# A change to a kernel

A Trainium2 kernel in raw Bass. Each change is traced through the code before it is run; then its result is given, and at the end why.

## The inputs

The reference program's inputs, by name, type and shape:

~~~text
L0_attn_inp: float32 [4, 2048, 512]
L0_attn_W_in: float32 [512, 2048]
L0_attn_conv_w: float32 [4, 1, 1024]
L0_attn_conv_b: float32 [1024]
L0_attn_W_x: float32 [1024, 32]
L0_attn_W_dt: float32 [1024, 1024]
L0_attn_b_dt: float32 [1024]
L0_attn_W_out: float32 [1024, 512]
L0_attn_A: float32 [1024, 16]
L0_attn_D: float32 [1024]
L0_ffn_W_r: float32 [512, 512]
L0_ffn_W_k: float32 [512, 512]
L0_ffn_W_v: float32 [512, 512]
L0_ffn_mu_r: float32 [512]
L0_ffn_mu_k: float32 [512]
~~~

## The kernel

This version passes the check below. Parts that the changes do not touch are left out, as marked.

~~~python
from contextlib import ExitStack
import concourse.bass as bass
from concourse import mybir
F32 = mybir.dt.float32
F32R = mybir.dt.float32r
ALU = mybir.AluOpType
ACT = mybir.ActivationFunctionType
P = 128
BATCH, SEQ, DM = 4, 2048, 512
DI, DS, KC = 1024, 16, 4
EPS = 1e-5
NB = DM // P
ND = DI // P
PAD_L, PAD_R = 1, 2
FT = 512
FJ = FT // P
FC = SEQ // FT
NX = FC
T = 256
TJ = T // P
TH = T + PAD_L + PAD_R
MC = SEQ // T
SG = 4
SD = 2
NG = DS // SG
NU = NG * ND
NC = 4
NH = 8
NM = 4
NL = 4
NA = 3
NP = 3
ROW = SEQ + PAD_L + PAD_R
def ffn_phase(nc, name, x_in, w_r, w_k, w_v, mu_r, mu_k, out, ahead, hT_pad=None):
# ... lines 35 to 37 left out
    with ExitStack() as ctx:
        def sb(n, shape, dt=F32):
            return ctx.enter_context(nc.sbuf_tensor(f"{name}_{n}", shape, dt))
        def sem(n):
            return ctx.enter_context(nc.semaphore(f"{name}_{n}"))
        ident = sb("ident", [P, P])
# ... lines 44 to 75 left out
        ps_kr = [ctx.enter_context(nc.psum_tensor(f"{name}_ps_kr{n}", [P, 512], F32)) for n in range(2)]
        ps_v = [ctx.enter_context(nc.psum_tensor(f"{name}_ps_v{n}", [P, 512], F32)) for n in range(FJ)]
        ps_t = [ctx.enter_context(nc.psum_tensor(f"{name}_ps_t{n}", [P, 512], F32)) for n in range(2)]
# ... lines 79 to 125 left out
        W_ORDER = (1, 0, 2)
        def groups(nth, of=range(NB)):
            return [(NB * nth + o, W_ORDER[nth], o) for o in of]
        def over_chunks(eng, prologue, body):
            if prologue:
                prologue()
            with eng.Fori(0, BATCH - 1) as b:
                for c in range(FC):
                    body(b, c, FC * b + c, 0)
            for c in range(FC):
                body(BATCH - 1, c, FC * (BATCH - 1) + c, FC - c)
        def norms_before_2(i, left):
            return 2 * i + 3 - {1: 2, 2: 1}.get(left, 0)
# ... lines 139 to 199 left out
            def power(which, k):
                pool.wait_ge(s_ve, k + 1)
                nc.gpsimd.tensor_tensor(rstd[:, which], ve[:, which], half[:, :], ALU.pow).then_inc(s_rs, 1)
            def shift(i, slot):
                pool.wait_ge(s_tc, NB * (i + 1))
                pool.wait_ge(s_prev, i + 1)
                pool.wait_ge(s_xr, i)
                nc.gpsimd.tensor_tensor(dsh[:, :, :], xhT[:, slot, :, 1:FT + 1], xhT[:, slot, :, 0:FT],
                                        ALU.subtract).then_inc(s_dsh, 1)
            def first_shift():
                pool.wait_ge(s_prev, 1)
                for f in range(NB):
                    pool.wait_ge(s_tc, f + 1)
                    nc.gpsimd.tensor_tensor(dsh[:, f, :], xhT[:, 0, f, 1:FT + 1], xhT[:, 0, f, 0:FT],
                                            ALU.subtract).then_inc(s_dsh0, 1)
            def prologue():
                power(0, 0)
                first_shift()
                power(0, 1)
                shift(1, 1)
                power(0, 2)
            def body(b, c, i, left):
                if left == 0 or left > 2:
                    shift(i + 2, c % 2)
                if mixer:
                    power(1, norms_before_2(i, left))
                if left == 0 or left > 3:
                    power(0, norms_before_2(i, left) + 1 if mixer else i + 3)
            over_chunks(pool, prologue, body)
        @block.scalar
        def _(act):
            def copy_weights(nth, of=range(NB)):
                for g, n, o in groups(nth, of):
                    act.wait_ge(s_wt, g + 1)
                    nc.scalar.activation(w_hi[:, n, o, :], ps_t[o % 2][:, :], ACT.Copy).then_inc(s_wh, 1)
            def first_high_xk():
                for f in range(NB):
                    act.wait_ge(s_mk, f + 1)
                    nc.scalar.activation(xk_hi[:, f, :], mix[:, f, :], ACT.Copy).then_inc(s_hi0, 1)
            def copy_xhT(i, slot, seq_start):
                if not (isinstance(i, int) and i < 2):
                    act.wait_ge(s_xr, i - 1)
                if seq_start:
                    nc.scalar.activation(xhT[:, slot, :, 0], ident[:, 0:NB], ACT.Copy, scale=0.0).then_inc(s_prev, 1)
                else:
                    act.wait_ge(s_tc, NB * i)
                    nc.scalar.activation(xhT[:, slot, :, 0], xhT[:, 1 - slot, :, FT], ACT.Copy).then_inc(s_prev, 1)
                for f in range(NB):
                    act.wait_ge(s_t, NB * i + f + 1)
                    nc.scalar.activation(xhT[:, slot, f, 1:FT + 1], ps_t[f % 2][:, :], ACT.Copy).then_inc(s_tc, 1)
            def high_xk(i):
                if not (isinstance(i, int) and i == 0):
                    act.wait_ge(s_kr, 2 * NB * i - NB)
                act.wait_ge(s_mk, NB * (i + 1))
                nc.scalar.activation(xk_hi[:, :, :], mix[:, :, :], ACT.Copy).then_inc(s_hi, 1)
            def high_xr(i):
                if not (isinstance(i, int) and i == 0):
                    act.wait_ge(s_kr, 2 * NB * i)
                act.wait_ge(s_mr, NB * (i + 1))
                nc.scalar.activation(xr_hi[:, :, :], mix[:, :, :], ACT.Copy).then_inc(s_hi, 1)
            def copy_k(i, tiles=range(NB)):
                for d in tiles:
                    act.wait_ge(s_kr, 2 * NB * i + d + 1)
                    nc.scalar.activation(ka[:, d, :], ps_kr[d % 2][:, :], ACT.Relu).then_inc(s_kre, 1)
                    act.wait_ge(s_kre, 2 * NB * i + d + 1)
                    nc.scalar.activation(ka[:, d, :], ka[:, d, :], ACT.Square).then_inc(s_sq, 1)
                    act.wait_ge(s_sq, NB * i + d + 1)
                    nc.scalar.activation(ka_hi[:, d, :], ka[:, d, :], ACT.Copy).then_inc(s_relu, 1)
            def copy_r(i, tiles):
                if not (isinstance(i, int) and i == 0):
                    act.wait_ge(s_x1, FJ * i)
                for j in tiles:
                    act.wait_ge(s_kr, 2 * NB * i + NB + j + 1)
                    nc.scalar.activation(rt[:, j, :], ps_kr[j % 2][:, :], ACT.Tanh, scale=0.5).then_inc(s_kre, 1)
            def second_norm(i, c):
                act.wait_ge(s_nb, i + 1)
                for j in range(FJ):
                    nc.scalar.activation(h2[:, j, :], x[c][:, j, :], ACT.Identity, bias=shift2[:, j:j + 1],
                                         scale=rstd[:, 1, j:j + 1]).then_inc(s_h2, 1)
            def add_second_norm(i, c):
                for j in range(FJ):
                    ins = nc.scalar.activation(x[c][:, j, :], x[c][:, j, :], ACT.Identity, bias=shift2[:, j:j + 1],
                                               scale=gain2[:, j:j + 1])
                ins.then_inc(s_xs, 1)
            def copy_h2T(i, blocks):
                for f in blocks:
                    act.wait_ge(s_t2, NB * i + f + 1)
                    nc.scalar.activation(h2T[:, f, 0:FT], ps_t[f % 2][:, :], ACT.Copy).then_inc(s_t2c, 1)
            def prologue():
                act.wait_ge(s_id, 3)
                copy_weights(0)
                copy_xhT(0, 0, True)
                first_high_xk()
                copy_weights(1, range(2))
                high_xr(0)
                copy_k(0, range(2))
                copy_weights(1, range(2, NB))
                copy_k(0, range(2, NB))
                copy_weights(2)
                copy_xhT(1, 1, False)
                high_xk(1)
                copy_r(0, range(FJ))
                high_xr(1)
# ... lines 303 to 328 left out
        def _(dve):
            V = nc.vector
            def moments(src, j):
                V.bn_stats(out=stats[:, j, :], in_=src[:, j, :]).then_inc(s_st, 1)
            def statistics(which, k):
                st = 2 * FJ * k
                dve.wait_ge(s_st, st + FJ)
                V.memset(mark[:, :], 0.0)
                for j in range(FJ):
                    V.bn_aggr(out=mv[:, which, j, :], in_=stats[:, j, :]).then_inc(s_st, 1)
                dve.wait_ge(s_st, st + 2 * FJ)
                V.tensor_scalar(ve[:, which], mv[:, which, :, 1], EPS, None, ALU.add).then_inc(s_ve, 1)
                dve.wait_ge(s_rs, k + 1)
            def norm(which, src, dst, k, done, before):
                for j in range(FJ):
                    moments(src, j)
                statistics(which, k)
                before()
                for j in range(FJ):
                    V.tensor_scalar(dst[:, j, :], src[:, j, :], mv[:, which, j, 0:1], rstd[:, which, j:j + 1],
                                    ALU.subtract, ALU.mult).then_inc(done, 1)
            def norm1(i, slot, k, nth):
                dve.wait_ge(s_x[slot], 16 * nth)
                def free():
                    if not (isinstance(i, int) and i == 0):
                        dve.wait_ge(s_t, NB * i)
                norm(0, x[slot], hx, k, s_hx, free)
            def mixed(i, slot, n, lo, hi, done, low):
# ... lines 357 to 364 left out
                for f in range(NB):
                    V.scalar_tensor_tensor(out=mix[:, f, :], in0=dsh[:, f, :], scalar=mu[:, n, f:f + 1],
                                           in1=xhT[:, slot, f, 0:FT], op0=ALU.mult, op1=ALU.add).then_inc(done, 1)
                dve.wait_ge(s_hi, 2 * i + 1 - n)
                V.tensor_tensor(lo[:, :, :], mix[:, :, :], hi[:, :, :].bitcast(F32), ALU.subtract).then_inc(low, 1)
            def mixed_k(i, slot):
                mixed(i, slot, 1, xk_lo, xk_hi, s_mk, s_xk)
            def mixed_r(i, slot):
                mixed(i, slot, 0, xr_lo, xr_hi, s_mr, s_xr)
            def split_k(i):
                for d in range(NB):
                    dve.wait_ge(s_relu, NB * i + d + 1)
                    V.tensor_tensor(ka_lo[:, d, :], ka[:, d, :], ka_hi[:, d, :].bitcast(F32),
                                    ALU.subtract).then_inc(s_ka, 1)
            def centre(half):
                for c in range(2 * half, 2 * half + 2):
                    dve.wait_ge(s_mean, c + 1)
                    for f in range(NB):
                        w = ahead.w_in[:, f, 512 * c:512 * (c + 1)]
                        ins = V.tensor_tensor(w, w, ps_kr[c % 2][:, :], ALU.subtract)
                    ins.then_inc(s_cen, 1)
            def split_weights(nth, of=range(NB)):
                for g, n, o in groups(nth, of):
                    dve.wait_ge(s_wh, g + 1)
                    V.tensor_tensor(w_lo[:, n, o, :], ps_t[o % 2][:, :], w_hi[:, n, o, :].bitcast(F32),
                                    ALU.subtract).then_inc(s_wc, 1)
            def first_mixed_k():
                dve.wait_ge(s_mu, 2 * 16)
                for f in range(NB):
                    dve.wait_ge(s_dsh0, f + 1)
                    V.scalar_tensor_tensor(out=mix[:, f, :], in0=dsh[:, f, :], scalar=mu[:, 1, f:f + 1],
                                           in1=xhT[:, 0, f, 0:FT], op0=ALU.mult, op1=ALU.add).then_inc(s_mk, 1)
                for f in range(NB):
                    dve.wait_ge(s_hi0, f + 1)
                    ins = V.tensor_tensor(xk_lo[:, f, :], mix[:, f, :], xk_hi[:, f, :].bitcast(F32), ALU.subtract)
                ins.then_inc(s_xk, 1)
# ... lines 401 to 412 left out
            def body(b, c, i, left):
                if mixer and left == 1:
                    centre(0)
                for j in range(FJ):
                    dve.wait_ge(s_v, FJ * i + j + 1)
                    dve.wait_ge(s_kre, 2 * NB * i + NB + j + 1)
                    V.scalar_tensor_tensor(out=rt[:, j, :], in0=rt[:, j, :], scalar=1.0, in1=ps_v[j][:, :],
                                           op0=ALU.add, op1=ALU.mult).then_inc(s_vt, 1)
                    dve.wait_ge(s_vt, FJ * i + j + 1)
                    V.scalar_tensor_tensor(out=x[c][:, j, :], in0=rt[:, j, :], scalar=0.25, in1=x[c][:, j, :],
                                           op0=ALU.mult, op1=ALU.add).then_inc(s_x1, 1)
                    if mixer:
                        dve.wait_ge(s_x1, FJ * i + j + 1)
                        moments(x[c], j)
                if mixer:
# ... lines 428 to 430 left out
                    V.scalar_tensor_tensor(out=shift2[:, :], in0=mv[:, 1, :, 0], scalar=-1.0, in1=rstd[:, 1],
                                           op0=ALU.mult, op1=ALU.mult)
                    V.tensor_scalar(gain2[:, :], rstd[:, 1], 1.0, None, ALU.add).then_inc(s_nb, 1)
                if mixer and left == 1:
                    centre(1)
# ... lines 436 to 446 left out
        def _(pe):
            M = nc.tensor
            def turn_weights(nth, of=range(NB)):
                for g, n, c in groups(nth, of):
                    if c == 0:
                        pe.wait_ge(s_w[n], 16)
                    if c >= 2 or nth == 2:
                        pe.wait_ge(s_wc, g - 1)
                    elif nth == 1:
                        pe.wait_ge(s_tc, NB - 1 + c)
                    for o in range(NB):
                        ins = M.transpose(ps_t[c % 2][:, o * P:(o + 1) * P],
                                          w_nat[n][:, o, c * P:(c + 1) * P], ident[:, :])
                    ins.then_inc(s_wt, 1)
            def turn(i, src, ready, done, copied_before, blocks=range(NB)):
                pe.wait_ge(ready, FJ * (i + 1))
                for f in blocks:
                    copied_before(f)
                    for j in range(FJ):
                        ins = M.transpose(ps_t[f % 2][:, j * P:(j + 1) * P], src[:, j, f * P:(f + 1) * P], ident[:, :])
                    ins.then_inc(done, 1)
            def turn1(i):
                def bank(f):
                    if f >= 2:
                        pe.wait_ge(s_tc, NB * i + f - 1)
                    elif isinstance(i, int) and i < 2:
                        pe.wait_ge(s_wc, (2 * i + 1) * NB - 1 + f)
                    elif mixer and not (isinstance(i, int) and i < 3):
                        pe.wait_ge(s_t2c, NB * (i - 2))
                    else:
                        pe.wait_ge(s_tc, NB * i)
                turn(i, hx, s_hx, s_t, bank)
            def turn2(i, blocks=range(NB)):
                def bank(f):
                    if f >= 2:
                        pe.wait_ge(s_t2c, NB * i + f - 1)
                    elif isinstance(i, int) and i >= BATCH * FC - 2:
                        pe.wait_ge(s_tc, NB * BATCH * FC)
                        if i == BATCH * FC - 1:
                            pe.wait_ge(s_t2c, NB * i)
                    else:
                        pe.wait_ge(s_tc, NB * (i + 3))
                turn(i, h2, s_h2, s_t2, bank, blocks)
            def bank_free(n, first):
                if not (first and n < 2):
                    pe.wait_ge(s_kre, n - 1)
            def split_product(ps, terms):
                last = len(terms) - 1
                for n, (a_hi, a_lo, b_hi, b_lo) in enumerate(terms):
                    M.matmul(ps, a_hi, b_lo, start=(n == 0), stop=False)
                    M.matmul(ps, a_hi, b_hi, start=False, stop=False)
                    ins = M.matmul(ps, a_lo, b_hi, start=False, stop=(n == last))
                return ins
            def k_products(i, tiles=range(NB)):
                pe.wait_ge(s_xk, i + 1)
                for d in tiles:
                    bank_free(2 * NB * i + d, isinstance(i, int) and i == 0 and d < 2)
                    o = slice(d * P, (d + 1) * P)
                    ins = split_product(ps_kr[d % 2][:, :], [
                        (w_hi[:, 1, f, o], w_lo[:, 1, f, o], xk_hi[:, f, :], xk_lo[:, f, :]) for f in range(NB)])
                    ins.then_inc(s_kr, 1)
            def r_products(i, tiles=range(FJ)):
                pe.wait_ge(s_xr, i + 1)
                for j in tiles:
                    bank_free(2 * NB * i + NB + j, False)
                    t = slice(j * P, (j + 1) * P)
                    ins = split_product(ps_kr[j % 2][:, :], [
                        (xr_hi[:, f, t], xr_lo[:, f, t], w_hi[:, 0, f, :], w_lo[:, 0, f, :]) for f in range(NB)])
                    ins.then_inc(s_kr, 1)
            def v_products(i, c):
                pe.wait_ge(s_ka, NB * (i + 1))
                if c == 0:
                    pe.wait_ge(s_xk, i + 2)
                else:
                    pe.wait_ge(s_vt, FJ * i)
                for j in range(FJ):
                    t = slice(j * P, (j + 1) * P)
                    ins = split_product(ps_v[j][:, :], [
                        (ka_hi[:, d, t], ka_lo[:, d, t], w_hi[:, 2, d, :], w_lo[:, 2, d, :]) for d in range(NB)])
                    ins.then_inc(s_v, 1)
            def prologue():
                pe.wait_ge(s_id, 3)
                turn_weights(0)
                turn1(0)
                turn_weights(1, range(2))
                k_products(0, range(2))
                turn_weights(1, range(2, NB))
                k_products(0, range(2, NB))
                turn_weights(2)
                turn1(1)
                r_products(0)
            def w_in_means(half):
                for c in range(2 * half, 2 * half + 2):
                    if half:
                        pe.wait_ge(s_cen, c - 1)
                    for f in range(NB):
                        ins = M.matmul(ps_kr[c % 2][:, :], mean_w[:, :], ahead.w_in[:, f, 512 * c:512 * (c + 1)],
                                       start=(f == 0), stop=(f == NB - 1))
                    ins.then_inc(s_mean, 1)
# ... lines 546 to 566 left out
def bcast(ap, n):
    return ap.unsqueeze(1).to_broadcast([ap.shape[0], n, ap.shape[1]])
def mixer_phase(nc, hT_pad, xs_in, ahead, w_dt, w_out, w_k, mu_r, mu_k, bc_dram, out):
    xs_v = xs_in.rearrange("b (c j p) d -> (b c) p j d", c=MC, p=P)
    out_v = out.rearrange("b (c j p) d -> (b c) p j d", c=MC, p=P)
    LAST = BATCH * MC - 1
    with ExitStack() as ctx:
        def sb(n, shape):
            return ctx.enter_context(nc.sbuf_tensor(f"mx_{n}", shape, F32))
        def sem(n):
            return ctx.enter_context(nc.semaphore(f"mx_{n}"))
        ident = sb("ident", [P, P])
# ... lines 579 to 581 left out
        cw, cb, bdt, d_sb, a_sb = ahead.cw, ahead.cb, ahead.bdt, ahead.d, ahead.a
# ... lines 583 to 593 left out
        hc = sb("hc", [P, NC, SD, T])
        hp = sb("hp", [P, NH, SG - SD, T])
        xo = sb("xo", [P, TJ, DM])
        ps_y = [ctx.enter_context(nc.psum_tensor(f"mx_ps_y{n}", [P, 512], F32)) for n in range(2)]
        ps_da = [ctx.enter_context(nc.psum_tensor(f"mx_ps_da{n}", [P, SD, T], F32)) for n in range(NA)]
        ps_m = [ctx.enter_context(nc.psum_tensor(f"mx_ps_m{n}", [P, 512], F32)) for n in range(NP)]
# ... lines 600 to 612 left out
        s_u = sem("u_ready")
# ... lines 614 to 622 left out
        s_du = sem("du_ready")
        s_m1 = sem("dbu_ready")
        s_da = sem("da_ready")
        s_sc = sem("scanned")
        s_kd = sem("psum_state_kept")
        s_st = sem("sbuf_state_kept")
        s_m2 = sem("psum_states_times_c")
        s_pr = sem("sbuf_states_times_c")
        s_rc = sem("psum_states_summed")
        s_r = sem("sbuf_states_summed")
        s_zc = sem("z_copied")
        s_zs = sem("z_silu")
        s_yd = sem("yd_ready")
        s_ya = sem("last_state_added")
        s_g = sem("gated")
        s_x = sem("xs_loaded")
        s_o = sem("out_ready")
        s_out = ahead.s_x2
        s_rst = sem("state_zeroed")
        block = ctx.enter_context(nc.Block())
        IN_AT = [NG * b - NU - 9 for b in range(ND)]
        GATE_AT = [NG * b - 11 for b in range(ND)]
        BC_AT = [-10]
        DU_AT = [NG * b - 1 for b in range(ND)]
        DT_AT = [NG * b - 8 for b in range(ND)]
        U_SILU_AT = [2 * NG * k - NU - 3 for k in range(ND // 2)]
        Z_SILU_AT = [2 * NG * k - 3 for k in range(ND // 2)]
        YG_AT = [NG * b + NG + 5 for b in range(ND)]
        OUT_AT = [NU - 6, NU - 2, NU + 2, NU + 7, NU + 11, NU + 14, NU + 15, NU + 18]
        OUT_PARTS = len(OUT_AT) // TJ
        LAST_OUT_AT = [24, 26]
        EVAC_AT = [NU + 9, NU + 20]
        TAPS, ZCOPY, COPY = 1, 1, 2
        RELU, EXP, LOG, ADD = 2, 2, 3, 5
        KEEP_LAG, SUMC_LAG, SUM_LAG = 1, 3, 4
        TIMES = list(range(0, NU - NG, 2)) + list(range(NU - NG, NU))
        TIMES_AT = [n + 4 if n < NU - NG else n + 3 for n in TIMES]
        EARLIEST = IN_AT[0]
        DA_BANK = [p % NA for p in range(2 * NU - 1)] + [1]
        def is0(i):
            return isinstance(i, int) and i == 0
        def due(units, n, i, lag=0):
            shifts = [s for s in (2, 1, 0, -1) if not isinstance(i, int) or 0 <= i + s <= LAST]
            return [(b, s) for s in shifts for b, at in enumerate(units) if at + lag == n - NU * s]
        def due_before(units, n, lag=0):
            return [(b, c) for c in (1, 0) for b, at in enumerate(units) if at + lag + NU * c == n]
        def due_after(units, n, lag=0):
            return [b for b, at in enumerate(units) if at + lag == NU + n]
        def m_bank(b):
            return ps_m[b % 2]
        def in_bank(b):
            return ps_m[(b + 1) % 2]
        ps_c = ps_m[2]
        def over_chunks(eng, prologue, body, sequence=None, epilogue=None):
            if prologue:
                prologue()
            if sequence:
                sequence(0)
# ... lines 681 to 694 left out
        def _(sp):
            def load_hT(b, c, par):
                sp.dma_start(hT[par][:, :, :], hT_pad[:, :, bass.ds(ROW * b + T * c, TH)]).then_inc(s_ht[par], 16)
            def spread(g, dst, done, first):
                rows = bc_dram[first + SG * g:first + SG * (g + 1), :].rearrange("s t -> (s t)")
                sp.dma_start(dst[:, g].rearrange("p s t -> p (s t)"),
                             rows.unsqueeze(0).to_broadcast([P, SG * T])).then_inc(done[g], 16)
            def store_bc(i):
                sp.wait_ge(s_bc, 16 * (i + 1))
                sp.dma_start(bc_dram[:, :], bc[:, :]).then_inc(s_bcd, 16)
            def store_out(i):
                sp.wait_ge(s_o, TJ * (i + 1))
                sp.dma_start(out_v[i], xo[:, :, :]).then_inc(s_out, 16)
# ... lines 708 to 737 left out
            def last_pair(b):
                for par in range(2):
                    chunk(MC * b + MC - 2 + par, par, b + 1, par)
# ... lines 741 to 751 left out
            for c in range(MC - 1):
                chunk(MC * (BATCH - 1) + c, c % 2, BATCH - 1, c + 2)
            sp.wait_ge(s_pz, ND * (LAST + 1))
            sp.dma_start(ahead.tokens(0), out.rearrange("b (c j p) d -> (b c) p j d", c=FC, p=P)[0]).then_inc(ahead.s_x0, 16)
            sp.dma_start(ahead.tokens(1), w_k.rearrange("(o p) c -> p o c", p=P)).then_inc(ahead.s_wk, 16)
            for n, m in enumerate((mu_r, mu_k)):
                sp.dma_start(ahead.mu[:, n, :], m.rearrange("(o p) -> p o", p=P),
                             allow_slow_non_contiguous=True).then_inc(ahead.s_mu, 16)
            store_out(LAST - 1)
            sp.wait_ge(s_out, 16 * LAST)
            sp.dma_start(xo[:, :, :], xs_v[LAST]).then_inc(s_x, 16)
            store_out(LAST)
        @block.gpsimd
        def _(pool):
            G = nc.gpsimd
            G.memset(ident[:, :], 0.0).then_inc(s_id, 1)
            pool.wait_ge(s_id, 1)
            G.affine_select(out=ident[:, :], in_=ident[:, :], compare_op=ALU.not_equal, fill=1.0,
                            base=0, pattern=[[-1, P]], channel_multiplier=1).then_inc(s_id, 1)
            def add_log(c, b):
                d = dl[:, b % NL, :]
                pool.wait_ge(s_sp, ND * c + (b + 1))
                G.tensor_tensor(d, d, en[:, b % 2, :], ALU.add).then_inc(s_dl, 1)
            def times_c(c, n):
                b, g = divmod(n, NG)
                k = 1 if b == ND - 1 else 2
                if b == 0:
                    for m in range(k):
                        pool.wait_ge(s_cl[g + m], 16 * (c + 1))
                h = hp[:, n % NH:n % NH + k, :, :]
                pool.wait_ge(s_st, NU * c + (n + k))
                G.tensor_tensor(h, h, cs[:, g:g + k, SD:SG, :], ALU.mult).then_inc(s_pr, k)
            def delta_u(c, cp, b):
                pool.wait_ge(s_dl, ND * c + b + 1)
                G.tensor_tensor(du[:, b % 2, :], dl[:, b % NL, :], u[:, cp, b, :], ALU.mult).then_inc(s_du, 1)
            def prologue():
                for n in range(EARLIEST, 0):
                    for b, c in due_before(DT_AT, n, ADD):
                        add_log(c, b)
                    for b, c in due_before(DU_AT, n):
                        delta_u(c, c, b)
            def body(i, par):
                for n in range(NU):
# ... lines 795 to 797 left out
                    if g == 0:
                        pool.wait_ge(s_du, ND * i + b + 1)
                    if not (is0(i) and n < NM):
                        pool.wait_ge(s_sc, 2 * NU * i + 2 * (n - NM + 1))
                    G.tensor_tensor(dbu[:, n % NM], bs[:, g], bcast(du[:, b % 2, :], SG), ALU.mult).then_inc(s_m1, 1)
                    for m, s in due(TIMES_AT, n, i):
                        times_c(i + s, TIMES[m])
# ... lines 805 to 808 left out
            def epilogue():
                for n in range(NU):
                    for m in due_after(TIMES_AT, n):
                        times_c(LAST, TIMES[m])
            over_chunks(pool, prologue, body, None, epilogue)
        @block.scalar
        def _(act):
            A = nc.scalar
            def first_tap(c, cp, b):
                act.wait_ge(s_pi, ND * c + (b + 1))
                if not (isinstance(c, int) and c < 2):
                    act.wait_ge(s_yd, ND * (c - 2) + (b + 1))
                A.activation(u[:, cp, b, :], in_bank(b)[:, 0:T], ACT.Identity, bias=cb[:, b:b + 1],
                             scale=cw[:, 0, b:b + 1]).then_inc(s_c0, 1)
            def silu_u(c, cp, k):
                q = u[:, cp, 2 * k:2 * k + 2, :]
                act.wait_ge(s_cq, ND * c + (2 * k + 2))
                A.activation(q, q, ACT.Silu).then_inc(s_u, 2)
            def copy_z(c, cp, b):
                act.wait_ge(s_pz, ND * c + (b + 1))
                if b == 0 and not (isinstance(c, int) and c < 2):
                    act.wait_ge(s_po, TJ * (c - 1))
                A.activation(gy[:, cp, b, :], m_bank(b)[:, 0:T], ACT.Copy).then_inc(s_zc, 1)
            def silu_z(c, cp, k):
                q = gy[:, cp, 2 * k:2 * k + 2, :]
                act.wait_ge(s_zc, ND * c + (2 * k + 2))
                A.activation(q, q, ACT.Silu).then_inc(s_zs, 2)
            def copy_bc(c):
                act.wait_ge(s_pb, c + 1)
                if not is0(c):
                    act.wait_ge(s_bcd, 16 * c)
                A.activation(bc[:, :], ps_c[0:2 * DS, 0:T], ACT.Copy).then_inc(s_bc, 16)
            def relu(c, b):
                act.wait_ge(s_pd, ND * c + (b + 1))
                if not (is0(c) and b < 2):
                    act.wait_ge(s_dl, ND * c + (b - 1))
                A.activation(en[:, b % 2, :], m_bank(b)[:, 0:T], ACT.Abs, bias=bdt[:, b:b + 1]).then_inc(s_abs, 1)
                A.activation(dl[:, b % NL, :], m_bank(b)[:, 0:T], ACT.Relu, bias=bdt[:, b:b + 1]).then_inc(s_rl, 1)
            def exp_neg(c, b):
                act.wait_ge(s_abs, ND * c + (b + 1))
                A.activation(en[:, b % 2, :], en[:, b % 2, :], ACT.Exp, scale=-1.0).then_inc(s_en, 1)
            def log(c, b):
                act.wait_ge(s_en, ND * c + (b + 1))
                A.activation(en[:, b % 2, :], en[:, b % 2, :], ACT.Ln, bias=1.0).then_inc(s_sp, 1)
            def keep(c, n):
                b, g = divmod(n, NG)
                act.wait_ge(s_sc, 2 * (NU * c + n + 1))
                A.activation(hst[:, b, SG * g + SD:SG * (g + 1)], hp[:, n % NH, :, T - 1], ACT.Copy).then_inc(s_st, 1)
            def before(p):
                return max(q for q in range(p - 2 * NU, p) if DA_BANK[q % (2 * NU)] == DA_BANK[p])
            def bank_scanned(i, p):
                if not is0(i) or before(p) >= 0:
                    act.wait_ge(s_sc, 2 * NU * i + (before(p) + 1))
            def keep_psum(i, p):
                m = before(p) // 2
                if is0(i) and m < 0:
                    return
                b, g = divmod(m % NU, NG)
                act.wait_ge(s_m2, NU * i + (m + 1))
                A.activation(hst[:, b, SG * g:SG * g + SD], ps_da[DA_BANK[p]][:, :, T - 1], ACT.Copy).then_inc(s_kd, 1)
            def psum_kept(i, p):
                m = before(p) // 2
                if not is0(i) or m >= 0:
                    act.wait_ge(s_kd, NU * i + (m + 1))
            def prologue():
                act.wait_ge(s_wv, 16 * 6)
                A.preload_act_table_set("silu_and_others")
                for n in range(EARLIEST, 0):
                    for b, c in due_before(IN_AT, n, TAPS):
                        first_tap(c, c, b)
                    if n == DT_AT[0] + RELU:
                        A.preload_act_table_set("natural_log_exp_and_others")
                    for b, c in due_before(DT_AT, n, RELU):
                        relu(c, b)
                    for b, c in due_before(GATE_AT, n, ZCOPY):
                        copy_z(c, c, b)
                    for b, c in due_before(BC_AT, n, COPY):
                        copy_bc(c)
                    for b, c in due_before(DT_AT, n, EXP):
                        exp_neg(c, b)
                    for b, c in due_before(DT_AT, n, LOG):
                        log(c, b)
                    if due_before(Z_SILU_AT, n):
                        A.preload_act_table_set("silu_and_others")
                    for k, c in due_before(U_SILU_AT, n):
                        silu_u(c, c, k)
                    for k, c in due_before(Z_SILU_AT, n):
                        silu_z(c, c, k)
                    if due_before(Z_SILU_AT, n):
                        A.preload_act_table_set("natural_log_exp_and_others")
            def body(i, par):
                for n in range(NU):
# ... lines 901 to 911 left out
                        for k in range(SD):
                            s = SG * g + SD * half + k
                            ins = A.activation(ps_da[DA_BANK[p]][:, k, :], dl[:, b % NL, :], ACT.Exp, scale=a_sb[:, b, s:s + 1])
                        ins.then_inc(s_da, 1)
                        if half == 0:
                            for bb, s in due(DT_AT, n, i, RELU):
                                relu(i + s, bb)
                            for bb, s in due(IN_AT, n, i, TAPS):
                                first_tap(i + s, (par + s) % 2, bb)
                    if n >= KEEP_LAG:
                        keep(i, n - KEEP_LAG)
                    elif not is0(i):
                        keep(i - 1, NU + n - KEEP_LAG)
                    for bb, s in due(GATE_AT, n, i, ZCOPY):
                        copy_z(i + s, (par + s) % 2, bb)
                    for bb, s in due(BC_AT, n, i, COPY):
                        copy_bc(i + s)
                    for bb, s in due(DT_AT, n, i, EXP):
                        exp_neg(i + s, bb)
                    for bb, s in due(DT_AT, n, i, LOG):
                        log(i + s, bb)
                    if due(Z_SILU_AT, n, i):
                        A.preload_act_table_set("silu_and_others")
                        for k, s in due(Z_SILU_AT, n, i):
                            silu_z(i + s, (par + s) % 2, k)
                        for k, s in due(U_SILU_AT, n, i):
                            silu_u(i + s, (par + s) % 2, k)
                        A.preload_act_table_set("natural_log_exp_and_others")
            def epilogue():
                for n in range(NU):
                    if n < KEEP_LAG:
                        keep(LAST, NU + n - KEEP_LAG)
            over_chunks(act, prologue, body, None, epilogue)
        @block.vector
        def _(dve):
            V = nc.vector
            def weights():
                dve.wait_ge(s_wv, 16 * 6)
            def conv(c, cp, b, step):
                q = u[:, cp, b, :]
                if step == 1:
                    dve.wait_ge(s_c0, ND * c + (b + 1))
                else:
                    dve.wait_ge(s_cv, (KC - 2) * ND * c + ((KC - 2) * b + step - 1))
                V.scalar_tensor_tensor(out=q, in0=in_bank(b)[:, step:step + T], scalar=cw[:, step, b:b + 1],
                                       in1=q, op0=ALU.mult, op1=ALU.add).then_inc(s_cq if step == KC - 1 else s_cv, 1)
            def with_skip(c, cp, b):
                dve.wait_ge(s_r, NU * c + NG * (b + 1))
                V.scalar_tensor_tensor(out=ps_y[b % 2][:, 0:T], in0=u[:, cp, b, :], scalar=d_sb[:, b:b + 1],
                                       in1=ps_y[b % 2][:, 0:T], op0=ALU.mult, op1=ALU.add).then_inc(s_yd, 1)
            def add_last_state(c, b):
                y = ps_y[b % 2][:, 0:T]
                dve.wait_ge(s_yd, ND * c + (b + 1))
                V.tensor_tensor(y, y, hp[:, (NG * (b + 1) - 1) % NH, SG - SD - 1, :], ALU.add).then_inc(s_ya, 1)
            def gated(c, cp, b):
                q = gy[:, cp, b, :]
                dve.wait_ge(s_zs, ND * c + (b + 1))
                dve.wait_ge(s_ya, ND * c + (b + 1))
                V.tensor_tensor(q, ps_y[b % 2][:, 0:T], q, ALU.mult).then_inc(s_g, 1)
            def residual(c, j):
                dve.wait_ge(s_po, TJ * c + (j + 1))
                dve.wait_ge(s_x, 16 * (c + 1))
                ps = ps_m[j] if isinstance(c, int) and c == LAST else ps_c
                V.tensor_tensor(xo[:, j, :], ps[:, :], xo[:, j, :], ALU.add).then_inc(s_o, 1)
            def scan(i, n, half, k):
                b, g = divmod(n, NG)
                p = 2 * n + half
                if k == 0:
                    dve.wait_ge(s_da, 2 * NU * i + (p + 1))
                s = SD * half + k
                da = ps_da[DA_BANK[p]][:, k, :]
                ins = V.tensor_tensor_scan(da if half == 0 else hp[:, n % NH, k, :], da, dbu[:, n % NM, s, :],
                                           hst[:, b, SG * g + s:SG * g + s + 1], ALU.mult, ALU.add)
                if k == SD - 1:
                    ins.then_inc(s_sc, 1)
            def times_c(i, n):
                b, g = divmod(n, NG)
                dve.wait_ge(s_sc, 2 * NU * i + (2 * n + 1))
                if b == 0:
                    dve.wait_ge(s_cl[g], 16 * (i + 1))
                if not (is0(i) and n < NC):
                    dve.wait_ge(s_rc, NU * i + (n - NC + 1))
                V.tensor_tensor(hc[:, n % NC, :, :], ps_da[DA_BANK[2 * n]][:, :, :], cs[:, g, 0:SD, :],
                                ALU.mult).then_inc(s_m2, 1)
            def prologue():
                weights()
                for n in range(EARLIEST, 0):
                    for b, c in due_before(IN_AT, n, TAPS):
                        for step in range(1, KC):
                            conv(c, c, b, step)
            seq = {}
            def sequence(b):
                if not is0(b):
                    dve.wait_ge(s_st, NU * MC * b)
                    dve.wait_ge(s_kd, NU * MC * b)
                V.memset(hst[:, :, :], 0.0).then_inc(s_rst, 1)
                seq["now"] = b
            def finish(i, par, n):
                for b, s in due(YG_AT, n, i):
                    add_last_state(i + s, b)
                for j, s in due(EVAC_AT, n, i):
                    residual(i + s, j)
                for b, s in due(YG_AT, n, i):
                    gated(i + s, (par + s) % 2, b)
            def taps(i, par, n, step):
                for b, s in due(IN_AT, n, i, TAPS):
                    conv(i + s, (par + s) % 2, b, step)
            def body(i, par):
                for n in range(NU):
# ... lines 1021 to 1026 left out
                        if n == NU - 2:
                            dve.wait_ge(s_kd, NU * i)
                    dve.wait_ge(s_m1, NU * i + (n + 1))
                    if not (is0(i) and n < NH):
                        dve.wait_ge(s_r, NU * i + (n - NH + 1))
                    scan(i, n, 0, 0)
                    scan(i, n, 0, 1)
                    scan(i, n, 1, 0)
                    times_c(i, n)
                    for b, s in due(YG_AT, n, i):
                        with_skip(i + s, (par + s) % 2, b)
                    scan(i, n, 1, 1)
                    taps(i, par, n, 1)
                    taps(i, par, n, 2)
                    finish(i, par, n)
                    taps(i, par, n, 3)
            def epilogue():
                for n in range(NU):
                    for b in due_after(YG_AT, n):
                        with_skip(LAST, LAST % 2, b)
                        add_last_state(LAST, b)
                        gated(LAST, LAST % 2, b)
                for j in range(TJ):
                    residual(LAST, j)
            over_chunks(dve, prologue, body, sequence, epilogue)
        @block.tensor
        def _(pe):
            M = nc.tensor
            def input_product(c, cp, b):
                if is0(c):
                    if b >= 2:
                        pe.wait_ge(s_cq, b - 1)
                elif not (isinstance(c, int) and c == 1 and b == 0):
                    pe.wait_ge(s_rl, ND * (c - 1) + b)
                if b == 0:
                    pe.wait_ge(s_ht[cp], 8 * (c - cp) + 16)
                for f in range(NB):
                    ins = M.matmul(in_bank(b)[:, 0:TH], w_in_sb[:, f, b * P:(b + 1) * P], hT[cp][:, f, :],
                                   start=(f == 0), stop=(f == NB - 1))
                ins.then_inc(s_pi, 1)
            def gate_product(c, cp, b):
                if isinstance(c, int) and c == LAST and b > 0:
                    pe.wait_ge(s_rl, ND * c + b - 1)
                else:
                    pe.wait_ge(s_cq, ND * (c + 1) + b)
                for f in range(NB):
                    ins = M.matmul(m_bank(b)[:, 0:T], w_in_sb[:, f, DI + b * P:DI + (b + 1) * P], hT[cp][:, f, PAD_L:PAD_L + T],
                                   start=(f == 0), stop=(f == NB - 1))
                ins.then_inc(s_pz, 1)
            def bc_product(c, cp):
                if not (isinstance(c, int) and c < 2):
                    pe.wait_ge(s_o, TJ * (c - 1))
                pe.wait_ge(s_u, ND * (c + 1))
                for k in range(ND):
                    ins = M.matmul(ps_c[0:2 * DS, 0:T], w_x_sb[:, k, :], u[:, cp, k, :],
                                   start=(k == 0), stop=(k == ND - 1))
                ins.then_inc(s_pb, 1)
            def dt_product(c, cp, b):
                pe.wait_ge(s_zc, ND * c + (b + 1))
                pe.wait_ge(s_u, ND * (c + 1))
                for k in range(ND):
                    ins = M.matmul(m_bank(b)[:, 0:T], w_dt_sb[:, k, b * P:(b + 1) * P], u[:, cp, k, :],
                                   start=(k == 0), stop=(k == ND - 1))
                ins.then_inc(s_pd, 1)
            def out_product(c, cp, j, bs):
                if bs[0] == 0 and j == 0:
                    pe.wait_ge(s_bc, 16 * (c + 2))
                elif bs[0] == 0:
                    pe.wait_ge(s_o, TJ * c + j)
                pe.wait_ge(s_g, ND * c + (bs[-1] + 1))
                for b in bs:
                    ins = M.matmul(ps_c[:, :], gy[:, cp, b, j * P:(j + 1) * P], w_out_sb[:, b, :],
                                   start=(b == 0), stop=(b == ND - 1), skip_group_check=True)
                if bs[-1] == ND - 1:
                    ins.then_inc(s_po, 1)
            def last_out_product(j, bs):
                if bs[0] == 0:
                    pe.wait_ge(s_rl, ND * (LAST + 1))
                pe.wait_ge(s_g, ND * LAST + (bs[-1] + 1))
                for b in bs:
                    ins = M.matmul(ps_m[j][:, :], gy[:, LAST % 2, b, j * P:(j + 1) * P], w_out_sb[:, b, :],
                                   start=(b == 0), stop=(b == ND - 1), skip_group_check=True)
                if bs[-1] == ND - 1:
                    ins.then_inc(s_po, 1)
            def sum_psum_states(c, n):
                b, g = divmod(n, NG)
                if g == 0 and (b >= 2 or not is0(c)):
                    pe.wait_ge(s_g, ND * c + (b - 1))
                pe.wait_ge(s_m2, NU * c + (n + 1))
                for k in range(SD):
                    ins = M.matmul(ps_y[b % 2][:, 0:T], ident[:, :], hc[:, n % NC, k, :],
                                   start=(g == 0 and k == 0), stop=False, skip_group_check=True)
                ins.then_inc(s_rc, 1)
            def sum_states(c, n):
                b, g = divmod(n, NG)
                pe.wait_ge(s_pr, NU * c + (n + 1))
                last = 1 if g == NG - 1 else 0
                for k in range(SG - SD - last):
                    ins = M.matmul(ps_y[b % 2][:, 0:T], ident[:, :], hp[:, n % NH, k, :],
                                   start=False, stop=(g == NG - 1), skip_group_check=True)
                ins.then_inc(s_r, 1)
            def prologue():
                for n in range(EARLIEST, 0):
                    for b, c in due_before(DT_AT, n):
                        pe.wait_ge(s_wdt, 16)
                        dt_product(c, c, b)
                    for b, c in due_before(GATE_AT, n):
                        gate_product(c, c, b)
                    for b, c in due_before(IN_AT, n):
                        input_product(c, c, b)
                    for b, c in due_before(BC_AT, n):
                        pe.wait_ge(s_wv, 16 * 6)
                        bc_product(c, c)
                pe.wait_ge(s_id, 2)
                pe.wait_ge(s_wo, 16)
# ... lines 1142 to 1168 left out
            def epilogue():
                for n in range(SUM_LAG):
                    if n == 2:
                        for j in range(TJ):
                            last_out_product(j, range(4, 6))
                    if n == 3:
                        for j in range(TJ):
                            last_out_product(j, range(6, 7))
                    sum_states(LAST, NU + n - SUM_LAG)
                    if n < SUMC_LAG:
                        sum_psum_states(LAST, NU + n - SUMC_LAG)
                for j in range(TJ):
                    last_out_product(j, range(7, 8))
            over_chunks(pe, prologue, body, None, epilogue)
class Ahead:
    def __init__(self, nc, ctx, w_in, conv_w, conv_b, w_x, b_dt, d_vec, a_mat):
        def sb(n, shape):
            return ctx.enter_context(nc.sbuf_tensor(f"mx_{n}", shape, F32))
        def sem(n):
            return ctx.enter_context(nc.semaphore(f"mx_{n}"))
# ... lines 1189 to 1214 left out
    def tokens(self, n):
        return self.w_in[:, n, :].rearrange("p (j d) -> p j d", j=FJ)
    def channels(self, n):
        return self.w_in[:, n, :].rearrange("p (f t) -> p f t", f=NB)
def program(nc, inp, w_in, conv_w, conv_b, w_x, w_dt, b_dt, w_out, a_mat, d_vec, w_r, w_k, w_v, mu_r, mu_k, out):
    xs = nc.dram_tensor("xs_scratch", (BATCH, SEQ, DM), F32).ap()
    x2 = nc.dram_tensor("x2_scratch", (BATCH, SEQ, DM), F32).ap()
    hT_pad = nc.dram_tensor("hT_scratch", (P, NB, BATCH * ROW), F32).ap()
    bc_dram = nc.dram_tensor("bc_scratch", (2 * DS, T), F32).ap()
    with ExitStack() as ctx:
        ahead = Ahead(nc, ctx, w_in, conv_w, conv_b, w_x, b_dt, d_vec, a_mat)
        ffn_phase(nc, "f1", inp, w_r, w_k, w_v, mu_r, mu_k, xs, ahead, hT_pad)
        mixer_phase(nc, hT_pad, xs, ahead, w_dt, w_out, w_k, mu_r, mu_k, bc_dram, x2)
        ffn_phase(nc, "f2", x2, w_r, w_k, w_v, mu_r, mu_k, out, ahead)
_INS = ["L0_attn_inp", "L0_attn_W_in", "L0_attn_conv_w", "L0_attn_conv_b", "L0_attn_W_x", "L0_attn_W_dt",
        "L0_attn_b_dt", "L0_attn_W_out", "L0_attn_A", "L0_attn_D", "L0_ffn_W_r", "L0_ffn_W_k", "L0_ffn_W_v",
        "L0_ffn_mu_r", "L0_ffn_mu_k"]
def kernel(**inputs):
# ... lines 1233 to 1237 left out
    for name in _INS:
        a = np.ascontiguousarray(inputs[name])
        arrays[f"in_{name}"] = a
        args.append(nc.dram_tensor(f"in_{name}", a.shape, mybir.dt.from_np(a.dtype), kind="ExternalInput").ap())
    args.append(nc.dram_tensor("out_dram", (BATCH, SEQ, DM), F32, kind="ExternalOutput").ap())
# ... lines 1243 to 1246 left out
~~~

## The check

Each version is built for the chip and then run in the instruction-level simulator with its race detector on. The run must end, and the outputs must be finite and agree with the reference within bounds. A version can fail by a data race, a semaphore race, a deadlock, NaN or inf, wrong values, a read of memory that it has not written, or a refusal by the build. The simulator fills memory that was never written with NaN and refuses most reads of bytes that still belong to an earlier tile.

## Change 1, to the kernel above

~~~diff
--- before.py
+++ after.py
@@ -632,8 +632,8 @@
         s_r = sem("sbuf_states_summed")
         s_zc = sem("z_copied")
         s_zs = sem("z_silu")
-        s_yd = sem("yd_ready")
-        s_ya = sem("last_state_added")
+        s_yd = sem("skip_in_psum")
+        s_ya = sem("last_states_added")
         s_g = sem("gated")
         s_x = sem("xs_loaded")
         s_o = sem("out_ready")
@@ -647,6 +647,7 @@
         DT_AT = [NG * b - 8 for b in range(ND)]
         U_SILU_AT = [2 * NG * k - NU - 3 for k in range(ND // 2)]
         Z_SILU_AT = [2 * NG * k - 3 for k in range(ND // 2)]
+        SKIP_AT = [NG * b - 1 for b in range(ND)]
         YG_AT = [NG * b + NG + 5 for b in range(ND)]
         OUT_AT = [NU - 6, NU - 2, NU + 2, NU + 7, NU + 11, NU + 14, NU + 15, NU + 18]
         OUT_PARTS = len(OUT_AT) // TJ
@@ -668,6 +669,8 @@
             return [(b, c) for c in (1, 0) for b, at in enumerate(units) if at + lag + NU * c == n]
         def due_after(units, n, lag=0):
             return [b for b, at in enumerate(units) if at + lag == NU + n]
+        def y_sum(b):
+            return ps_y[b % 2][:, T * (b // 2 % 2):T * (b // 2 % 2 + 1)]
         def m_bank(b):
             return ps_m[b % 2]
         def in_bank(b):
@@ -817,13 +820,18 @@
             def first_tap(c, cp, b):
                 act.wait_ge(s_pi, ND * c + (b + 1))
                 if not (isinstance(c, int) and c < 2):
-                    act.wait_ge(s_yd, ND * (c - 2) + (b + 1))
+                    act.wait_ge(s_du, ND * (c - 2) + (b + 1))
                 A.activation(u[:, cp, b, :], in_bank(b)[:, 0:T], ACT.Identity, bias=cb[:, b:b + 1],
                              scale=cw[:, 0, b:b + 1]).then_inc(s_c0, 1)
             def silu_u(c, cp, k):
                 q = u[:, cp, 2 * k:2 * k + 2, :]
                 act.wait_ge(s_cq, ND * c + (2 * k + 2))
                 A.activation(q, q, ACT.Silu).then_inc(s_u, 2)
+            def skip(c, cp, b):
+                act.wait_ge(s_u, ND * c + 2 * (b // 2) + 2)
+                if not (is0(c) and b < 4):
+                    act.wait_ge(s_g, ND * c + (b - 3))
+                A.activation(y_sum(b), u[:, cp, b, :], ACT.Copy, scale=d_sb[:, b:b + 1]).then_inc(s_yd, 1)
             def copy_z(c, cp, b):
                 act.wait_ge(s_pz, ND * c + (b + 1))
                 if b == 0 and not (isinstance(c, int) and c < 2):
@@ -888,6 +896,8 @@
                         exp_neg(c, b)
                     for b, c in due_before(DT_AT, n, LOG):
                         log(c, b)
+                    for b, c in due_before(SKIP_AT, n):
+                        skip(c, c, b)
                     if due_before(Z_SILU_AT, n):
                         A.preload_act_table_set("silu_and_others")
                     for k, c in due_before(U_SILU_AT, n):
@@ -930,6 +940,8 @@
                         exp_neg(i + s, bb)
                     for bb, s in due(DT_AT, n, i, LOG):
                         log(i + s, bb)
+                    for bb, s in due(SKIP_AT, n, i):
+                        skip(i + s, (par + s) % 2, bb)
                     if due(Z_SILU_AT, n, i):
                         A.preload_act_table_set("silu_and_others")
                         for k, s in due(Z_SILU_AT, n, i):
@@ -955,19 +967,16 @@
                     dve.wait_ge(s_cv, (KC - 2) * ND * c + ((KC - 2) * b + step - 1))
                 V.scalar_tensor_tensor(out=q, in0=in_bank(b)[:, step:step + T], scalar=cw[:, step, b:b + 1],
                                        in1=q, op0=ALU.mult, op1=ALU.add).then_inc(s_cq if step == KC - 1 else s_cv, 1)
-            def with_skip(c, cp, b):
+            def add_last_states(c, b):
+                y = y_sum(b)
                 dve.wait_ge(s_r, NU * c + NG * (b + 1))
-                V.scalar_tensor_tensor(out=ps_y[b % 2][:, 0:T], in0=u[:, cp, b, :], scalar=d_sb[:, b:b + 1],
-                                       in1=ps_y[b % 2][:, 0:T], op0=ALU.mult, op1=ALU.add).then_inc(s_yd, 1)
-            def add_last_state(c, b):
-                y = ps_y[b % 2][:, 0:T]
-                dve.wait_ge(s_yd, ND * c + (b + 1))
-                V.tensor_tensor(y, y, hp[:, (NG * (b + 1) - 1) % NH, SG - SD - 1, :], ALU.add).then_inc(s_ya, 1)
+                for n in (NG * b + NG - 2, NG * b + NG - 1):
+                    V.tensor_tensor(y, y, hp[:, n % NH, SG - SD - 1, :], ALU.add).then_inc(s_ya, 1)
+                    dve.wait_ge(s_ya, 2 * (ND * c + b) + n % 2 + 1)
             def gated(c, cp, b):
                 q = gy[:, cp, b, :]
                 dve.wait_ge(s_zs, ND * c + (b + 1))
-                dve.wait_ge(s_ya, ND * c + (b + 1))
-                V.tensor_tensor(q, ps_y[b % 2][:, 0:T], q, ALU.mult).then_inc(s_g, 1)
+                V.tensor_tensor(q, y_sum(b), q, ALU.mult).then_inc(s_g, 1)
             def residual(c, j):
                 dve.wait_ge(s_po, TJ * c + (j + 1))
                 dve.wait_ge(s_x, 16 * (c + 1))
@@ -1008,7 +1017,7 @@
                 seq["now"] = b
             def finish(i, par, n):
                 for b, s in due(YG_AT, n, i):
-                    add_last_state(i + s, b)
+                    add_last_states(i + s, b)
                 for j, s in due(EVAC_AT, n, i):
                     residual(i + s, j)
                 for b, s in due(YG_AT, n, i):
@@ -1033,8 +1042,6 @@
                     scan(i, n, 0, 1)
                     scan(i, n, 1, 0)
                     times_c(i, n)
-                    for b, s in due(YG_AT, n, i):
-                        with_skip(i + s, (par + s) % 2, b)
                     scan(i, n, 1, 1)
                     taps(i, par, n, 1)
                     taps(i, par, n, 2)
@@ -1043,8 +1050,7 @@
             def epilogue():
                 for n in range(NU):
                     for b in due_after(YG_AT, n):
-                        with_skip(LAST, LAST % 2, b)
-                        add_last_state(LAST, b)
+                        add_last_states(LAST, b)
                         gated(LAST, LAST % 2, b)
                 for j in range(TJ):
                     residual(LAST, j)
@@ -1110,19 +1116,19 @@
                     ins.then_inc(s_po, 1)
             def sum_psum_states(c, n):
                 b, g = divmod(n, NG)
-                if g == 0 and (b >= 2 or not is0(c)):
-                    pe.wait_ge(s_g, ND * c + (b - 1))
+                if g == 0:
+                    pe.wait_ge(s_yd, ND * c + (b + 1))
                 pe.wait_ge(s_m2, NU * c + (n + 1))
                 for k in range(SD):
-                    ins = M.matmul(ps_y[b % 2][:, 0:T], ident[:, :], hc[:, n % NC, k, :],
-                                   start=(g == 0 and k == 0), stop=False, skip_group_check=True)
+                    ins = M.matmul(y_sum(b), ident[:, :], hc[:, n % NC, k, :],
+                                   start=False, stop=False, skip_group_check=True)
                 ins.then_inc(s_rc, 1)
             def sum_states(c, n):
                 b, g = divmod(n, NG)
                 pe.wait_ge(s_pr, NU * c + (n + 1))
-                last = 1 if g == NG - 1 else 0
+                last = 1 if g >= NG - 2 else 0
                 for k in range(SG - SD - last):
-                    ins = M.matmul(ps_y[b % 2][:, 0:T], ident[:, :], hp[:, n % NH, k, :],
+                    ins = M.matmul(y_sum(b), ident[:, :], hp[:, n % NH, k, :],
                                    start=False, stop=(g == NG - 1), skip_group_check=True)
                 ins.then_inc(s_r, 1)
             def prologue():
~~~

### Trace

1. Hunks in order.
- `s_yd`, `s_ya`: new names for the semaphores only.
- `SKIP_AT = [NG * b - 1 ...]`: new slots 4b-1, for b = 0..7.
- `y_sum(b)`: bank `ps_y[b % 2]`, columns 0:256 or 256:512 by `b // 2 % 2`.
- `first_tap`: the wait on `s_yd` becomes `s_du`, guarding `u`.
- `skip`: ACT writes `y_sum(b)`, waits on `s_u` and `s_g`, increments `s_yd`.
- ACT prologue and body: calls of `skip`.
- `with_skip` is removed and `add_last_states` adds two states from `hp`. `gated` loses its `s_ya` wait.
- `finish`, DVE body and epilogue: the calls follow.
- `sum_psum_states`: the wait on `s_g` becomes `s_yd`, and `start` is always False.
- `sum_states`: k stops at 0 for g = 2 and 3.

2. Constants: NG = 16/4 = 4, ND = 8, NU = 32, MC = 8, LAST = 31. Slots of y: b=0 is bank 0 low, b=1 bank 1 low, b=2 bank 0 high, b=3 bank 1 high, b=4 bank 0 low again. A slot is reused after four blocks and a bank after two. Each half is 1 KiB, so both lie in one 2 KiB bank.

3. Does the accumulation onto ACT data work with no `start=True`? A matmul without the flag adds only where the written bit is set. `ps_y` is allocated first in the mixer, and f1 allocated `ps_kr` first, so the natural placement puts `ps_y` over `ps_kr`. The last users there are `w_in_means`, with 512 columns on 128 partitions. They start at f=0 and set the bits on the whole bank. Even if `ps_y` lay elsewhere, f1's `ps_v` products also fill whole banks. No mixer matmul into `ps_y` clears bits any more. The seed `u * d` is therefore added to, as the Trainium skill's PSUM page describes for a set bit. The suspicion of lost seeds closes on the full-width `ps_kr[c % 2][:, :]` product.

4. Is `skip` issued once per (c, b)? The prologue at n=-1 gives b=0, c=0. The body at n=3,7,...,27 gives b=1..7 with s=0, and n=31 gives b=0 of i+1. For i = 31 the shift 1 is excluded. Totals are 8 per chunk. The wait `s_yd >= 8c+b+1` in `sum_psum_states` at g=0 is met at ACT slot 4b-1 for a PE slot of 4b+3.

5. Are the `skip` waits satisfiable? For c=1, b=0: `s_u >= 10` (the silu of k=0 came at slot -35 of that chunk) and `s_g >= 5`, which is `gated(0, 4)`, due at DVE slot 16+9=25, before ACT slot 31. For c=0, b=4: `s_g >= 1`, with `gated(0,0)` at slot 9 and the skip at slot 15. DVE up to there needs `s_da` that ACT issued earlier. No cycle follows. At c=31, b=7, `s_g >= 252` is `gated(31,3)` at slot 21, before 27.

6. Is the `skip` operand legal? ACT writes fp32 to PSUM from SBUF with a [P,1] scale, which ScalarE allows. `d_sb` is loaded with the weights behind `act.wait_ge(s_wv, 16 * 6)`. The Copy function is in every table set. Whether the builder takes a pointer scale with Copy is not something the Trainium skill refuses; it says pointer scales work with any table.

7. Is `u` free when `first_tap(c, cp, b)` overwrites it? Readers of chunk c-2 are Pool's `delta_u`, PE's products and now `skip`. `s_du >= 8(c-2)+b+1` covers Pool. PE's dt products of c-2 finished before `relu` on ACT passed `s_pd`. `skip(c-2, b)` increments `s_yd`, PE waits for that before its own later `input_product(c, b)`, and ACT waits for `s_pi`. DVE no longer reads `u` for the skip. Closed.

8. `add_last_states(c, b)`: n = 4b+2 and 4b+3, slots n%8, plane 1. The Pool products are ordered by `s_pr` into `sum_states`, then `s_r >= 4(b+1)`. For b=0 the reads are at DVE slot 9, and `scan` refills slot 2 at n=10, later on the queue. At b=7 the reads are at slot 41, which is slot 9 of the next chunk, and slot 30%8=6 is refilled at slot 38+... n=38 would come first if the reads were later than that. Correction: 4b+2 for b=7 is 30, refilled at 38, yet the reads come at 41?

9. Recount: YG_AT = 4b+4+5 = 4b+9, so b=7 gives 37, not 41. Then 37 < 38, and in general 4b+9 < 4b+10, so the refill always comes after. The `s_ya` values are 2(8c+b)+1 then +2, matching the increments, and the second wait replaces the one removed from `gated`. The plane is dropped in `sum_states` for g=2 and g=3 and added here once each. The arithmetic is complete.

10. Which engines share a bank now? Before the change, PE's first write to `ps_y[b % 2]` waited for `gated` of b-2 through `pe.wait_ge(s_g, ND * c + (b - 1))`, and DVE entered only after `s_r` for the whole block. That kept a bank with one engine at a time. The `s_g` wait is gone from PE. The new `skip(b)` waits only for `gated` of b-4.

11. Trace b=2, c=0. ACT writes bank 0 high at slot 7, with waits `s_u >= 4` and no `s_g`. Bank 0 low belongs to b=0, whose states 0..3 PE sums at slots 4..7 (`SUM_LAG` 4). What orders ACT against them? ACT at slot 7 has passed `keep(0, 6)`, so `s_sc >= 14`. DVE at n=6 has no `s_r` wait (n < NH). `times_c(0, 5)` required `s_rc >= 2`, and `times_c(0,6)` `s_rc >= 3`. Nothing reaches `sum_states` of n=3, whose `s_r` increment ACT never awaits. So PE writes bank 0 low while ACT may write bank 0 high, all on 128 partitions.

12. A second pair: DVE's `add_last_states(0, 0)` and `gated(0, 0)` at slot 9 read and write bank 0 low. PE's `sum_psum_states` of n=8 (b=2, g=0) at slot 11 waits only `s_yd >= 3` and `s_m2 >= 9`. `times_c(0, 8)` is issued by DVE at slot 8, before the slot-9 adds. So nothing makes PE await the adds. ACT's write at slot 7 is also not ordered with them. In a middle chunk, b=4 has the same shape: `s_g` at 8c+1 covers b=0, but b=2 is in the same bank.

13. Does the half split save it? The Trainium skill's PSUM page says two engines on one bank and 32-partition quadrant collide even at disjoint columns, and that semaphores must guard by bank and quadrant. All 128 partitions are touched, so every quadrant is shared. The bytes differ, so a detector going only by bytes would stay silent. The check names a bank conflict among races.

14. Weighing: the counts, seed bits, `u` and `hp` reuse and the arithmetic hold. The fault is the missing order between ACT, PE and DVE within one `ps_y` bank, first met at chunk 0, b=2, between `skip` and `sum_states`. `over_chunks` and parts of the bodies are left out, but no printed wait covers it. The forecast is a PSUM bank conflict reported as a race, with some doubt about whether disjoint halves are flagged.

Verdict before the run: it fails with a data race (chance of passing: 32 in 100).

### Result

The version failed with a data race.

~~~text
PsumBankConflict: PSUM bank conflict (core 0): Activation WRITE(mx_ps_y0) and the earlier PE WRITE(mx_ps_y0) both use PSUM bank 0, partitions 0-31, and nothing orders them: the earlier instruction is PE instruction #3006 and engine Activation is only synchronized with PE instructions through #2998.
Prior Instruction I-37773 :  PE Matmult wait:S[mx_sbuf_states_times_c]>=4 out=[dt.float32@mx_ps_y0_set:[[512, 128], [1, 256]]] in=[dt.float32@mx_hp_set+1536:[[4096, 128], [1, 256]], dt.float32@mx_ident_set:[[128, 128], [1, 128]]] start_tensor_calc=False stop_tensor_calc=True tile_size=(128, 128) tile_position=(0, 0)  update:S[mx_sbuf_states_summed]++1
Current Instruction I-9350 : ACT Activation wait:S[mx_u_ready]>=4 out=[dt.float32@mx_ps_y0_set+256:[[512, 128], [1, 256]]] in=[dt.float32@mx_u_set+512:[[4096, 128], [1, 256]], 0, dt.float32@mx_d_set+2:[[8, 128], [1, 1]], 0] func=ActivationFunctionType.Copy  update:S[mx_skip_in_psum]++1
~~~

## Trying a fix

Step 11 found it: Activation's `skip(0, 2)`, waiting `mx_u_ready` >= 4, and PE #3006, `sum_states(0, 3)`, share bank 0 of `mx_ps_y0`. `skip` must await `gated` of b-2 instead; slot 4b-1 would then deadlock, so it moves to 4b+2. This also cures step 12.

~~~diff
--- before.py
+++ after.py
@@ -648,5 +648,5 @@
         U_SILU_AT = [2 * NG * k - NU - 3 for k in range(ND // 2)]
         Z_SILU_AT = [2 * NG * k - 3 for k in range(ND // 2)]
-        SKIP_AT = [NG * b - 1 for b in range(ND)]
+        SKIP_AT = [NG * b + 2 for b in range(ND)]
         YG_AT = [NG * b + NG + 5 for b in range(ND)]
         OUT_AT = [NU - 6, NU - 2, NU + 2, NU + 7, NU + 11, NU + 14, NU + 15, NU + 18]
@@ -830,6 +830,6 @@
             def skip(c, cp, b):
                 act.wait_ge(s_u, ND * c + 2 * (b // 2) + 2)
-                if not (is0(c) and b < 4):
-                    act.wait_ge(s_g, ND * c + (b - 3))
+                if not (is0(c) and b < 2):
+                    act.wait_ge(s_g, ND * c + (b - 1))
                 A.activation(y_sum(b), u[:, cp, b, :], ACT.Copy, scale=d_sb[:, b:b + 1]).then_inc(s_yd, 1)
             def copy_z(c, cp, b):
~~~

Each bank now passes in turn from `skip` to PE, to DVE, and after `gated` of b-2 to the next `skip`. `gated(b-2)` falls at DVE slot 4b+1, `skip(b)` at ACT slot 4b+2 and PE's first sum at 4b+3, so no cycle is seen. All eight skips stay in the chunk's body. Risks are a wait in the left-out bodies and the written bits that `start=False` relies on; both look smaller than the cure. Chance of passing: 85 in 100.

The patched version passed the check.

The run confirms that the bank conflict is gone, though the patched version was not run on a chip. The patch cures the fault: the wait orders `skip`, PE and DVE within each bank. It gives up seeding ahead at slot 4b-1, and with it the overlap of two blocks in one bank, which the halves of `y_sum` allowed; blocks in different banks can still overlap. The prologue's calls of `skip` now find nothing due. Neither hunk was tested alone.

## Why change 1 failed

The Trainium skill's PSUM page has the deciding rule: ordering goes by bank and 32-partition quadrant, not by bytes. Before the change, PE's `s_g` wait for `gated` of b-2 protected the bank, and DVE entered after `s_r`. On a chip, overlapping accesses give error 1004 and mostly dropped ACT writes; for TensorE against ScalarE writes at disjoint columns, the error was measured on one host only.

The trace in hindsight. The forecast was right, and step 11 decided it. Step 14's doubt whether disjoint halves are flagged is settled: they are. Step 13's "The check names a bank conflict among races" is false: the check as printed lists a data race and a semaphore race and names no bank conflict. The result shows that a bank conflict counts as a data race.

Step 8's "the reads come at 41" is false. The slot is 4·7+9 = 37, as step 9 corrects.

Step 12's "ACT's write at slot 7 is also not ordered with them" is false on the printed count. DVE at slot 9 first waits `s_da` 19. Two increments per ACT slot put that in slot 9, behind the skip (loop head left out).

Step 12's other pair, DVE's adds against PE's b=2 products, likely stands, with the PE body left out. In the patched version PE reaches them only after a `skip` that has awaited `gated` of b-2.

Step 3 guessed the placement. The patched version keeps `start=False` on the seed and passes, which agrees with its conclusion that the seed is added to.

To carry over. When a change packs two accumulators into halves of one PSUM bank, or gives a bank a new writing engine, check that every cross-engine pair on that bank and quadrant is ordered. Waits that only protect the reused half are not enough.
